# Longer score lead in attention, and an unrolled first layer-norm phase on the vector engine with the second batch's softmax-denominator reciprocal moved into it

A Trainium2 kernel in raw Bass, reviewed for correctness before it was run.

## The reference

~~~python
import numpy as np
import jax
import jax.numpy as jnp
def _softmax(x, axis=-1):
    return jax.nn.softmax(x, axis=axis)
def _gelu(x):
    return jax.nn.gelu(x, approximate=True)
def _silu(x):
    return jax.nn.silu(x)
def _sigmoid(x):
    return jax.nn.sigmoid(x)
def _layernorm(x, axis=-1, eps=1e-05):
    m = jnp.mean(x, axis=axis, keepdims=True)
    v = jnp.var(x, axis=axis, keepdims=True)
    return (x - m) / jnp.sqrt(v + eps)
def _scatter_add(tgt, idx, src, axis=0):
    return tgt.at[idx].add(src)
def _segment_sum(src, seg, n):
    return jax.ops.segment_sum(src, seg, n)
kernel_name = 'mk_seq_postln_d1_jaxref_r4_d1c03f'
def setup_inputs(seed: int=0):
    np.random.seed(seed)
    _w = jnp.asarray
    def _L0_attn_setup():
        import jax, jax.numpy as jnp
        import numpy as np
        B, S, HID = (2, 512, 512)
        NH, NG = (32, 8)
        HD = HID // NH
        KV = HD * NG
        key = jax.random.key(seed)
        ks = jax.random.split(key, 9)
        w = lambda k, shp: jax.random.normal(k, shp, dtype=jnp.float32) * 0.02
        return {'hidden_state': jax.random.normal(ks[0], (B, S, HID), dtype=jnp.float32), 'Wq': w(ks[1], (HID, HID)), 'bq': jnp.zeros((HID,), jnp.float32), 'Wk': w(ks[2], (HID, KV)), 'bk': jnp.zeros((KV,), jnp.float32), 'Wv': w(ks[3], (HID, KV)), 'bv': jnp.zeros((KV,), jnp.float32), 'Wo': w(ks[4], (HID, HID)), 'bo': jnp.zeros((HID,), jnp.float32)}
    _L0_attn_in = _L0_attn_setup()
    def _L0_ffn_setup():
        import jax, jax.numpy as jnp
        import numpy as np
        B, S, H = (1, 256, 512)
        I = 352
        E = 32
        K = 6
        G = 8
        TG = 3
        NSH = 2
        SCALE = 16.0
        C = 96
        def _moe_forward(x3, gate_w, w_gate_up, w_down, ws_gate_up, ws_down):
            b, s, h = x3.shape
            x = x3.reshape(-1, h)
            T = x.shape[0]
            logits = x @ gate_w.T
            grouped = logits.reshape(T, G, E // G)
            group_scores = jnp.max(grouped, axis=-1)
            _, group_idx = jax.lax.top_k(group_scores, TG)
            group_keep = jnp.zeros((T, G), bool).at[jnp.arange(T)[:, None], group_idx].set(True)
            masked = jnp.where(group_keep[..., None], grouped, 0.0)
            scores = masked.reshape(T, E)
            probs = jax.nn.softmax(scores.astype(jnp.float32), axis=-1)
            topk_w, topk_idx = jax.lax.top_k(probs, K)
            topk_w = topk_w * SCALE
            flat_e = topk_idx.reshape(-1)
            tok_idx = jnp.repeat(jnp.arange(T), K)
            oh = jax.nn.one_hot(flat_e, E, dtype=jnp.int32)
            pos = jnp.take_along_axis(jnp.cumsum(oh, axis=0) - 1, flat_e[:, None], axis=1)[:, 0]
            valid = pos < C
            slot = jnp.where(valid, flat_e * C + pos, E * C)
            buf = jnp.zeros((E * C + 1, h), x.dtype).at[slot].set(x[tok_idx])
            xb = buf[:E * C].reshape(E, C, h)
            gu = jnp.einsum('ech,ehf->ecf', xb, w_gate_up)
            g, u = jnp.split(gu, 2, axis=-1)
            act = jax.nn.silu(g) * u
            yb = jnp.einsum('eci,eih->ech', act, w_down)
            yflat = jnp.concatenate([yb.reshape(E * C, h), jnp.zeros((1, h), yb.dtype)], axis=0)
            y_pairs = yflat[slot].reshape(T, K, h)
            out = jnp.einsum('tk,tkh->th', topk_w.astype(x.dtype), y_pairs)
            gu_s = x @ ws_gate_up
            gs, us = jnp.split(gu_s, 2, axis=-1)
            out = out + jax.nn.silu(gs) * us @ ws_down
            return out.reshape(b, s, h)
        key = jax.random.key(seed)
        ks = jax.random.split(key, 6)
        s = 0.02
        return {'hidden_states': jax.random.normal(ks[0], (B, S, H), jnp.float32), 'gate_w': jax.random.normal(ks[1], (E, H), jnp.float32) * s, 'w_gate_up': jax.random.normal(ks[2], (E, H, 2 * I), jnp.float32) * s, 'w_down': jax.random.normal(ks[3], (E, I, H), jnp.float32) * s, 'ws_gate_up': jax.random.normal(ks[4], (H, 2 * I * NSH), jnp.float32) * s, 'ws_down': jax.random.normal(ks[5], (I * NSH, H), jnp.float32) * s}
    _L0_ffn_in = _L0_ffn_setup()
    _d = {'L0_attn_hidden_state': _L0_attn_in['hidden_state'], 'L0_attn_Wq': _L0_attn_in['Wq'], 'L0_attn_bq': _L0_attn_in['bq'], 'L0_attn_Wk': _L0_attn_in['Wk'], 'L0_attn_bk': _L0_attn_in['bk'], 'L0_attn_Wv': _L0_attn_in['Wv'], 'L0_attn_bv': _L0_attn_in['bv'], 'L0_attn_Wo': _L0_attn_in['Wo'], 'L0_attn_bo': _L0_attn_in['bo'], 'L0_ffn_gate_w': _L0_ffn_in['gate_w'], 'L0_ffn_w_gate_up': _L0_ffn_in['w_gate_up'], 'L0_ffn_w_down': _L0_ffn_in['w_down'], 'L0_ffn_ws_gate_up': _L0_ffn_in['ws_gate_up'], 'L0_ffn_ws_down': _L0_ffn_in['ws_down']}
    _x0 = _d['L0_attn_hidden_state']
    _d['L0_attn_hidden_state'] = jax.random.normal(jax.random.fold_in(jax.random.key(seed), 1), (2, 1024, 512), dtype=_x0.dtype)
    del _x0
    return _d
def reference(L0_attn_hidden_state, L0_attn_Wq, L0_attn_bq, L0_attn_Wk, L0_attn_bk, L0_attn_Wv, L0_attn_bv, L0_attn_Wo, L0_attn_bo, L0_ffn_gate_w, L0_ffn_w_gate_up, L0_ffn_w_down, L0_ffn_ws_gate_up, L0_ffn_ws_down):
    def _L0_attn_ref(hidden_state, Wq, bq, Wk, bk, Wv, bv, Wo, bo):
        import jax, jax.numpy as jnp
        import numpy as np
        B, S, HID = (2, 512, 512)
        NH, NG = (32, 8)
        HD = HID // NH
        KV = HD * NG
        bs, seq, _ = hidden_state.shape
        rep = NH // NG
        q = hidden_state @ Wq + bq
        k = hidden_state @ Wk + bk
        v = hidden_state @ Wv + bv
        q = q.reshape(bs, seq, NH, HD).transpose(0, 2, 1, 3)
        k = k.reshape(bs, seq, NG, HD).transpose(0, 2, 1, 3)
        v = v.reshape(bs, seq, NG, HD).transpose(0, 2, 1, 3)
        k = jnp.repeat(k, rep, axis=1)
        v = jnp.repeat(v, rep, axis=1)
        scores = jnp.einsum('bhqd,bhkd->bhqk', q, k) / jnp.sqrt(jnp.float32(HD))
        probs = jax.nn.softmax(scores, axis=-1)
        out = jnp.einsum('bhqk,bhkd->bhqd', probs, v)
        out = out.transpose(0, 2, 1, 3).reshape(bs, seq, HID)
        return out @ Wo + bo
    def _L0_ffn_ref(hidden_states, gate_w, w_gate_up, w_down, ws_gate_up, ws_down):
        import jax, jax.numpy as jnp
        import numpy as np
        B, S, H = (1, 256, 512)
        I = 352
        E = 32
        K = 6
        G = 8
        TG = 3
        NSH = 2
        SCALE = 16.0
        C = 96
        def _moe_forward(x3, gate_w, w_gate_up, w_down, ws_gate_up, ws_down):
            b, s, h = x3.shape
            x = x3.reshape(-1, h)
            T = x.shape[0]
            logits = x @ gate_w.T
            grouped = logits.reshape(T, G, E // G)
            group_scores = jnp.max(grouped, axis=-1)
            _, group_idx = jax.lax.top_k(group_scores, TG)
            group_keep = jnp.zeros((T, G), bool).at[jnp.arange(T)[:, None], group_idx].set(True)
            masked = jnp.where(group_keep[..., None], grouped, 0.0)
            scores = masked.reshape(T, E)
            probs = jax.nn.softmax(scores.astype(jnp.float32), axis=-1)
            topk_w, topk_idx = jax.lax.top_k(probs, K)
            topk_w = topk_w * SCALE
            flat_e = topk_idx.reshape(-1)
            tok_idx = jnp.repeat(jnp.arange(T), K)
            oh = jax.nn.one_hot(flat_e, E, dtype=jnp.int32)
            pos = jnp.take_along_axis(jnp.cumsum(oh, axis=0) - 1, flat_e[:, None], axis=1)[:, 0]
            valid = pos < C
            slot = jnp.where(valid, flat_e * C + pos, E * C)
            buf = jnp.zeros((E * C + 1, h), x.dtype).at[slot].set(x[tok_idx])
            xb = buf[:E * C].reshape(E, C, h)
            gu = jnp.einsum('ech,ehf->ecf', xb, w_gate_up)
            g, u = jnp.split(gu, 2, axis=-1)
            act = jax.nn.silu(g) * u
            yb = jnp.einsum('eci,eih->ech', act, w_down)
            yflat = jnp.concatenate([yb.reshape(E * C, h), jnp.zeros((1, h), yb.dtype)], axis=0)
            y_pairs = yflat[slot].reshape(T, K, h)
            out = jnp.einsum('tk,tkh->th', topk_w.astype(x.dtype), y_pairs)
            gu_s = x @ ws_gate_up
            gs, us = jnp.split(gu_s, 2, axis=-1)
            out = out + jax.nn.silu(gs) * us @ ws_down
            return out.reshape(b, s, h)
        return _moe_forward(hidden_states, gate_w, w_gate_up, w_down, ws_gate_up, ws_down)
    x = L0_attn_hidden_state
    x = _layernorm(x + _L0_attn_ref(x, L0_attn_Wq, L0_attn_bq, L0_attn_Wk, L0_attn_bk, L0_attn_Wv, L0_attn_bv, L0_attn_Wo, L0_attn_bo), axis=-1)
    x = _layernorm(x + _L0_ffn_ref(x, L0_ffn_gate_w, L0_ffn_w_gate_up, L0_ffn_w_down, L0_ffn_ws_gate_up, L0_ffn_ws_down), axis=-1)
    return x
_drawn_inputs = setup_inputs
def setup_inputs(seed=0):
    import zlib
    import numpy as np
    out = dict(_drawn_inputs(seed))
    spreads = {'L0_attn_bq': (0.0, 0.8),
     'L0_attn_bk': (0.0, 2.0),
     'L0_attn_bv': (0.0, 0.292),
     'L0_attn_bo': (0.0, 0.1)}
    factors = {'L0_attn_Wq': 8.0, 'L0_attn_Wk': 8.0, 'L0_attn_Wv': 7.626}
    for name, (base, spread) in spreads.items():
        noise = np.random.default_rng([zlib.crc32(name.encode()), seed]).standard_normal(out[name].shape)
        drawn = base * np.exp(spread * noise) if base else spread * noise
        out[name] = jnp.asarray(drawn.astype(out[name].dtype))
    for name, factor in factors.items():
        out[name] = (out[name] * factor).astype(out[name].dtype)
    return out
~~~

## The kernel before

This version passed the check below.

Parts that the change does not touch are left out, as marked.

~~~python
from contextlib import ExitStack
import concourse.bass as bass
from concourse import mybir
F32 = mybir.dt.float32
BF16 = mybir.dt.bfloat16
I32 = mybir.dt.int32
U32 = mybir.dt.uint32
ALU = mybir.AluOpType
ACT = mybir.ActivationFunctionType
AX = mybir.AxisListType
P = 128
NB, SEQ, H = 2, 1024, 512
T = NB * SEQ
HC = H // P
NH, NG, HD = 32, 8, 16
REP = NH // NG
KV = NG * HD
UNITS = NB * NG
QT = SEQ // P
BLK = 512
NBLK = T // BLK
BT = BLK // P
TT = T // P
TERMS = [(0, 0), (0, 1), (1, 0), (1, 1), (0, 2), (2, 0)]
KR = HD * len(TERMS)
KM = KR + 3
STEPS = 2 * QT
S_PER_STEP = 2
NS = REP * QT // 2
LEAD = 11
E, K, G, TG = 32, 6, 8, 3
C = 96
SCALE = 16.0
I = 352
FT = [(0, 128), (128, 128), (256, 96)]
SI = 704
SFT = [(n * P, min(P, SI - n * P)) for n in range((SI + P - 1) // P)]
NSF = len(SFT)
SLOT_EXPERTS = 2
FIRST_TABLE_STEP = 4
FP, FR = 2, 4
EPS = 1e-5
ROOM = 2048
GR = 4
def build(nc, x, Wq, bq, Wk, bk, Wv, bv, Wo, bo, gate_w, w_gate_up, w_down, ws_gate_up, ws_down, out):
    xf = x.rearrange("b s h -> (b s) h")
    of = out.rearrange("b s h -> (b s) h")
    q_parts = nc.dram_tensor("q_parts", (3, H, T), BF16).ap()
    k_parts = nc.dram_tensor("k_parts", (3, KV, T), BF16).ap()
    o_raw = nc.dram_tensor("o_raw", (UNITS, P, SEQ), F32).ap()
    inv_den = nc.dram_tensor("inv_den", (NB * NH, SEQ), F32).ap()
    x1_rows = nc.dram_tensor("x1_rows", (T, H), F32).ap()
    x1T_blocks = nc.dram_tensor("x1T_blocks", (NBLK, P, HC * BLK), F32).ap()
    total = nc.dram_tensor("total", (T + C, H), F32).ap()
    with ExitStack() as ctx:
        def sb(name, shape, dt, where=ctx):
            return where.enter_context(nc.sbuf_tensor(name, shape, dt))
        def sem(name):
            return ctx.enter_context(nc.semaphore(name))
        pair = [ctx.enter_context(nc.psum_tensor(f"pair{n}", [P, 1024], F32)) for n in range(4)]
        def bank(n):
            return pair[n // 2][:, (n % 2) * 512:(n % 2) * 512 + 512]
        ident = sb("ident", [P, P], F32)
        Wo_sb = sb("Wo_sb", [P, HC, H], F32)
        bo_bc = sb("bo_bc", [P, H], F32)
        gw_rows = sb("gw_rows", [E, H], F32)
        gwT = sb("gwT", [P, HC, E], F32)
        wsgu = sb("wsgu", [P, HC, 2 * SI], F32)
        wsd = sb("wsd", [P, NSF, H], F32)
        eps_col = sb("eps_col", [P, 1], F32)
        den_c = [sb(f"den_c{b}", [P, NH * SEQ // P], F32) for b in range(NB)]
        st1 = ExitStack()
        V_all = sb("V_all", [P, UNITS, QT, 32], F32, st1)
        V_unit = [sb(f"V_unit{k}", [P, QT, 32], F32, st1) for k in range(3)]
        Qa = [sb(f"Qa{k}", [KM, 2, REP, BLK], BF16, st1) for k in range(3)]
        Ka = [sb(f"Ka{k}", [KM, SEQ], BF16, st1) for k in range(3)]
        probs = [sb(f"probs{k}", [P, REP, BLK], F32, st1) for k in range(2)]
        rowmax = [sb(f"rowmax{k}", [P, NS], F32, st1) for k in range(2)]
        max_full = [sb(f"max_full{k}", [NS, P], F32, st1) for k in range(2)]
        max_rest = sb("max_rest", [NS, P], F32, st1)
        max_split = [sb(f"max_split{k}", [NS, 3, P], BF16, st1) for k in range(2)]
        o_sb = [sb(f"o_sb{k}", [P, BLK], F32, st1) for k in range(2)]
        sb("room", [P, ROOM], F32, st1)
        Wq_sb = sb("Wq_sb", [P, HC, H], F32, st1)
        Wk_sb = sb("Wk_sb", [P, HC, KV], F32, st1)
        Wv_sb = sb("Wv_sb", [P, HC, KV], F32, st1)
        bias_in = sb("bias_in", [P, HC + 1], F32, st1)
        bias_qk = sb("bias_qk", [P, HC + 1], F32, st1)
        bv_bc = sb("bv_bc", [P, KV], F32, st1)
        x_in = [sb(f"x_in{k}", [P, BT, H], F32, st1) for k in range(2)]
        xT = [sb(f"xT{k}", [P, HC, BLK], F32, st1) for k in range(2)]
        qk_full = [sb(f"qk_full{k}", [P, BLK], F32, st1) for k in range(2)]
        qk_rest = [sb(f"qk_rest{k}", [P, BLK], F32, st1) for k in range(2)]
        qk_split = [sb(f"qk_split{k}", [P, 3, BLK], BF16, st1) for k in range(2)]
        st1.close()
        st2 = ExitStack()
        logits = sb("logits", [P, TT, E], F32, st2)
        masked = sb("masked", [P, TT, E], F32, st2)
        gmax = sb("gmax", [P, TT, G], F32, st2)
        top8 = sb("top8", [P, TT, 8], F32, st2)
        r_gt = sb("r_gt", [P, TT, E], F32, st2)
        r_eq = sb("r_eq", [P, TT, E], F32, st2)
        r_cum = sb("r_cum", [P, TT, E], F32, st2)
        n_gt = sb("n_gt", [P, TT], F32, st2)
        keep_g = sb("keep_g", [P, TT, G], F32, st2)
        sel = sb("sel", [P, TT, E], F32, st2)
        sel_bf = sb("sel_bf", [P, TT, E], BF16, st2)
        seg8 = sb("seg8", [P, TT, G], F32, st2)
        seg16 = sb("seg16", [P, E, TT], F32, st2)
        seg32 = sb("seg32", [P, TT, E], F32, st2)
        zsum = sb("zsum", [P, TT], F32, st2)
        weight = sb("weight", [P, TT, E], F32, st2)
        tile_count = sb("tile_count", [P, E, TT], F32, st2)
        tile_cum = sb("tile_cum", [P, E, TT], F32, st2)
        slot_of = sb("slot_of", [P, E, TT], BF16, st2)
        before = sb("before", [P, P], BF16, st2)
        all_ones = sb("all_ones", [P, P], BF16, st2)
        iota_c = sb("iota_c", [P, TT, C], BF16, st2)
        facts = sb("facts", [P, E, TT, 6], BF16, st2)
        onehot = [sb(f"onehot{k}", [P, TT, C], BF16, st2) for k in range(2)]
        spare_row = sb("spare_row", [C, 1], F32, st2)
        table = sb("table", [C, E, 6], F32, st2)
        slot_w = sb("slot_w", [C, E], F32, st2)
        slot_src = sb("slot_src", [C, E], F32, st2)
        slot_src_i = sb("slot_src_i", [C, E], I32, st2)
        slot_dst_i = sb("slot_dst_i", [C, E], I32, st2)
        src_i = [sb(f"src_i{k}", [C, 1], I32, st2) for k in range(GR)]
        dst_i = [sb(f"dst_i{k}", [C, 1], I32, st2) for k in range(GR)]
        w_col = [sb(f"w_col{k}", [C, 1], F32, st2) for k in range(GR)]
        zero_rows = sb("zero_rows", [C, H], F32, st2)
        st3 = ExitStack()
        pre1 = [sb(f"pre1_{k}", [P, H], F32, st3) for k in range(2)]
        stats1 = [sb(f"stats1_{k}", [P, 6], F32, st3) for k in range(2)]
        mv1 = [sb(f"mv1_{k}", [P, 2], F32, st3) for k in range(2)]
        std1 = [sb(f"std1_{k}", [P, 2], F32, st3) for k in range(2)]
        x1_out = [sb(f"x1_out{k}", [P, BT, H], F32, st3) for k in range(2)]
        x1T = [sb(f"x1T{k}", [P, HC, BLK], F32, st3) for k in range(2)]
        logitT = [sb(f"logitT{k}", [P, P], F32, st3) for k in range(2)]
        num = [sb(f"num{k}", [P, HC, BLK], F32, st3) for k in range(2)]
        inv = [sb(f"inv{k}", [P, HC, BLK], F32, st3) for k in range(2)]
        x_res = [sb(f"x_res{k}", [P, BT, H], F32, st3) for k in range(2)]
        st3.close()
        st6 = ExitStack()
        wgu = [sb(f"wgu{k}", [P, HC, 2 * I], F32, st6) for k in range(2)]
        wd = [sb(f"wd{k}", [P, len(FT), H], F32, st6) for k in range(2)]
        xg = [sb(f"xg{k}", [C, H], F32, st6) for k in range(GR)]
        xgT = [sb(f"xgT{k}", [P, HC, C], F32, st6) for k in range(2)]
        e_sig = [sb(f"e_sig{k}", [P, len(FT), C], F32, st6) for k in range(2)]
        e_hid = [sb(f"e_hid{k}", [P, len(FT), C], F32, st6) for k in range(2)]
        e_out = [sb(f"e_out{k}", [C, H], F32, st6) for k in range(2)]
        st4 = ExitStack()
        sx = [sb(f"sx{k}", [P, HC, BLK], F32, st4) for k in range(2)]
        sx_rows = sb("sx_rows", [P, BT, H], F32, st4)
        s_sig = [sb(f"s_sig{k}", [P, BLK], F32, st4) for k in range(2)]
        s_hid = sb("s_hid", [P, NSF, BLK], F32, st4)
        s_sum = [sb(f"s_sum{k}", [P, BT, H], F32, st4) for k in range(2)]
        st4.close()
        st7 = ExitStack()
        wgu += [sb(f"wgu{k}", [P, HC, 2 * I], F32, st7) for k in range(2, GR)]
        wd += [sb(f"wd{k}", [P, len(FT), H], F32, st7) for k in range(2, GR)]
# ... lines 161 to 280 left out
        JOBS = HC + 1
        EARLY = NBLK // NB
        EARLY_TILES = S_PER_STEP * LEAD
        SKIPPED = (NBLK - EARLY) * (2 * JOBS + BT) - EARLY_TILES
# ... lines 285 to 289 left out
        def project_sync(sp):
            sp.dma_start(x_in[0][:], xf[0:BLK, :].rearrange("(t p) h -> p t h", p=P)).then_inc(x_loaded[0], 16)
            for dst, src in ((Wq_sb, Wq), (Wk_sb, Wk), (Wv_sb, Wv)):
                sp.dma_start(dst[:], src.rearrange("(c p) n -> p c n", p=P)).then_inc(w_loaded, 16)
            with nc.allow_non_contiguous_dma(reason="biases as columns"):
                sp.dma_start(bias_in[:, 0:HC], bq.rearrange("(c p) -> p c", p=P)).then_inc(w_loaded, 16)
                sp.dma_start(bias_in[:, HC:HC + 1], bk.rearrange("(c p) -> p c", p=P)).then_inc(w_loaded, 16)
# ... lines 297 to 316 left out
        def project_pool(pool):
# ... lines 318 to 325 left out
            for k in range(3):
                nc.gpsimd.memset(Ka[k][KR:KM, :], -1.0).then_inc(consts_made, 1)
                pool.wait_ge(consts_made, 3 + k)
            with pool.Fori(0, NB) as i:
                for m in range(2 * JOBS):
                    pool.wait_ge(rest_ready, 2 * JOBS * i + m + 3)
# ... lines 332 to 470 left out
        LOADS = 48 * len(TERMS)
        def by_units(eng, emit):
            emit(0, 0, 0)
            with eng.Fori(0, 4) as r:
                for j in range(3):
                    emit(3 * r + 1 + j, (1 + j) % 3, r + (1 + j) // 3)
            for u in range(13, UNITS):
                emit(u, u % 3, u // 3)
        def attend_sync(sp):
            for k in range(2):
                sp.wait_ge(parts_stored[k], 16 * (JOBS * NB + 1))
            def max_to_rows(u, qb, buf):
                sp.wait_ge(max_ready, 2 * u + qb + 3)
# ... lines 484 to 581 left out
        def stream_half(pe, u, buf, round_, j):
            i = j // 2
            rest = S_PER_STEP * (STEPS - LEAD)
            if i < rest:
                score_half(pe, 2 * u + 1, buf, NS + NS - rest + i, j % 2, round_)
# ... lines 587 to 593 left out
        def attend_tensor(pe):
# ... lines 595 to 615 left out
            def emit(u, buf, round_):
# ... lines 617 to 628 left out
                def stream(s, a):
                    if not final or s < STEPS - LEAD:
                        stream_half(pe, u, buf, round_, 2 * S_PER_STEP * s + a)
                for s in range(STEPS):
# ... lines 633 to 643 left out
                    stream(s, 3)
                    if final and s == STEPS - LEAD:
                        turn_max(pe, 2 * u + 1, 1, last=True)
                    if final and s > STEPS - LEAD:
                        i = s - (STEPS - LEAD) - 1
                        if i == 0:
                            pe.wait_ge(max_kept, 2 * UNITS)
# ... lines 651 to 655 left out
        def attend_vector(dve):
# ... lines 657 to 664 left out
            maxima(2, 0)
            with dve.Fori(1, UNITS - 2) as u:
                maxima(2 * u + 1, 1)
                maxima(2 * u + 2, 0)
            invert_den(dve, 0)
            for g in range(2 * UNITS - 3, 2 * UNITS):
                maxima(g, g % 2)
            keep_max(dve, 2 * UNITS - 1, 1, pair[0])
        def reduce_tile(dve, g, qb, n, tile):
            dve.wait_ge(s_ready, NS * g + n + 1)
            nc.vector.tensor_reduce(rowmax[qb][:, n:n + 1], tile[:], AX.X, ALU.max).then_inc(s_reduced, 1)
        def keep_max(dve, g, qb, tile):
            dve.wait_ge(max_turned, g + 3)
            dve.wait_ge(max_ready, g + 1)
            nc.vector.tensor_copy(max_full[qb][:], tile[0:NS, 0:P]).then_inc(max_kept, 1)
        def attend_scalar(act):
            for qb in range(2):
                act.sem_inc(o_stored[qb], 16)
            def copy_o(u, qb):
                act.wait_ge(pv_done, STEPS * u + QT * (qb + 1))
                act.wait_ge(o_stored[qb], 16 * u + 16)
                nc.scalar.activation(o_sb[qb][:], bank(7), ACT.Copy).then_inc(o_copied, 1)
            def emit(u, buf, _):
                first = known(u, 0)
                for s in range(STEPS):
                    if not (first and s < 2):
                        act.wait_ge(pv_done, STEPS * u + s - 1)
                    for h in range(REP):
                        n = REP * s + h
                        act.wait_ge(st_ready, REP * STEPS * u + n + 1)
                        nc.scalar.activation(probs[s % 2][:, h, :], bank(4 + (buf + n) % 3), ACT.Exp).then_inc(exp_done, 1)
                        if s == 0 and h == 2 and not first:
                            copy_o(u - 1, 1)
                        if s == QT and h == 2:
                            copy_o(u, 0)
            by_units(act, emit)
            copy_o(UNITS - 1, 1)
        heads = o_raw.rearrange("u (h r) n -> (u h) r n", h=REP)
        def load_den(eng, b):
            for qb in range(2):
                eng.wait_ge(o_stored[qb], 16 * NG * (b + 1) + 16)
            eng.dma_start(den_c[b][:], heads[b * NH:(b + 1) * NH, HD, :].rearrange("h (j n) -> h j n", j=P // NH))\
               .then_inc(den_loaded, 16)
        def store_inv(eng, b):
            eng.wait_ge(den_inv, b + 1)
            eng.dma_start(inv_den[b * NH:(b + 1) * NH, :].rearrange("h (j n) -> h j n", j=P // NH), den_c[b][:])\
               .then_inc(inv_stored, 16)
        def invert_den(dve, b):
            dve.wait_ge(den_loaded, 16 * (b + 1))
            nc.vector.reciprocal(den_c[b][:], den_c[b][:]).then_inc(den_inv, 1)
        def load_mix(sp, b, k):
            if b > 0:
                sp.wait_ge(y_done, BT * (NB * (b - 1) + k) + 3 * BT)
            sp.wait_ge(inv_stored, 16 * b + 16)
            for c in range(HC):
                rows = slice(b * NH + 8 * c, b * NH + 8 * c + 8)
                tok = slice(k * BLK, (k + 1) * BLK)
                sp.dma_start(num[k][:, c, :], heads[rows, 0:HD, tok]).then_inc(nd_loaded[k], 16)
                sp.dma_start(inv[k][:, c, :], inv_den[rows, tok].rearrange("h (a n) -> h a n", a=1).broadcast_to([8, HD, BLK]))\
                  .then_inc(nd_loaded[k], 16)
            blk = NB * b + k
            if b > 0:
                sp.wait_ge(pre_done, BT * (NB * (b - 1) + k) + 3 * BT)
            sp.dma_start(x_res[k][:], xf[blk * BLK:(blk + 1) * BLK, :].rearrange("(t p) h -> p t h", p=P))\
              .then_inc(res_loaded[k], 16)
        def mix_sync(sp):
            load_den(sp, 1)
            store_inv(sp, 1)
            for k in range(2):
                load_mix(sp, 1, k)
        ND = 16 * HC * 2
        def mix_piece(pool, b, i):
            k, i = i // (HC + BT), i % (HC + BT)
            if i < HC:
                pool.wait_ge(nd_loaded[k], ND * b + ND)
                nc.gpsimd.tensor_tensor(num[k][:, i, :], num[k][:, i, :], inv[k][:, i, :], ALU.mult).then_inc(mix_in, 1)
            else:
                pool.wait_ge(res_loaded[k], 16 * b + 16)
                pool.wait_ge(w2_loaded, 80)
                nc.gpsimd.tensor_tensor(x_res[k][:, i - HC, :], x_res[k][:, i - HC, :], bo_bc[:], ALU.add).then_inc(res_ready, 1)
        def mix_pool(pool):
            for i in range(2 * (HC + BT)):
                mix_piece(pool, 1, i)
        def project_part(pe, blk, k, t, c):
            if c == 0:
                if t == 0:
                    pe.wait_ge(mix_in, HC * blk + HC)
                pe.wait_ge(pre_done, BT * blk + t + 2 * BT - 1)
            mm = nc.tensor.matmul(bank(t % 2), num[k][:, c, t * P:(t + 1) * P], Wo_sb[:, c, :],
                                  start=(c == 0), stop=(c == HC - 1))
            if c == HC - 1:
                mm.then_inc(y_done, 1)
        def mix_tensor(pe):
            pe.sem_inc(logit_done, 1)
            pe.wait_ge(o_copied, 2 * UNITS)
            pe.wait_ge(gw_ready, 1)
            def turn_tile(blk, k, t):
                pe.wait_ge(x1_done, BT * blk + t + 1)
                pe.wait_ge(x1T_kept, BT * blk + t + 1)
                for c in range(HC):
                    last = nc.tensor.transpose(bank(2 + t % 2)[:, c * P:(c + 1) * P], x1_out[k][:, t, c * P:(c + 1) * P], ident[:])
                last.then_inc(x1_turned, 1)
            def block_logits(b, k):
                blk = 2 * b + k
                pe.wait_ge(x1T_kept, BT * blk + BT + 2)
                pe.wait_ge(logitT_kept, blk + 1)
                for c in range(HC):
                    for t in range(BT):
                        last = nc.tensor.matmul(bank(4)[E * t:E * t + E, k * P:(k + 1) * P], gwT[:, c, :],
                                                x1T[k][:, c, t * P:(t + 1) * P], start=(c == 0), stop=(c == HC - 1),
                                                tile_position=(0, E * t))
                last.then_inc(logitT_done, 1)
            def turn_logits(b, k):
                pe.wait_ge(logitT_kept, 2 * b + k + 3)
                if k == 0:
                    pe.wait_ge(logit_kept, b + 1)
                last = nc.tensor.transpose(bank(5)[:, k * P:(k + 1) * P], logitT[k][:], ident[:])
                if k == 1:
                    last.then_inc(logit_done, 1)
            def project_next(b, t):
                for c in range(HC):
                    project_part(pe, 2 * b + t // BT, t // BT, t % BT, c)
            for b in range(NB):
                for t in range(2 * BT):
                    if t + 2 < 2 * BT:
                        project_next(b, t + 2)
                    elif b + 1 < NB:
                        project_next(b + 1, t + 2 - 2 * BT)
                    turn_tile(2 * b + t // BT, t // BT, t % BT)
                    if t == BT:
                        block_logits(b, 0)
                    if t == BT + 1:
                        turn_logits(b, 0)
                block_logits(b, 1)
                turn_logits(b, 1)
        def mix_vector(dve):
            dve.sem_inc(pre_done, 2 * BT)
            dve.sem_inc(logit_kept, 1)
            invert_den(dve, 1)
            with dve.Fori(0, NB) as b:
                for k in range(2):
                    blk = 2 * b + k
                    dve.wait_ge(res_ready, BT * blk + BT)
                    dve.wait_ge(x1_stored[k], 16 * b + 16)
                    for t in range(BT):
                        n = BT * blk + t
                        dve.wait_ge(y_done, n + 2 * BT + 1)
                        nc.vector.tensor_tensor(pre1[t % 2][:], bank(t % 2), x_res[k][:, t, :], ALU.add).then_inc(pre_done, 1)
                        dve.wait_ge(pre_done, n + 2 * BT + 1)
                        nc.vector.bn_stats(stats1[t % 2][:], pre1[t % 2][:]).then_inc(stats_done, 1)
                        dve.wait_ge(stats_done, n + 1)
                        settle(dve)
                        nc.vector.bn_aggr(mv1[t % 2][:], stats1[t % 2][:]).then_inc(mv_done, 1)
                        dve.wait_ge(std_done, n + 1)
                        nc.vector.reciprocal(std1[t % 2][:, 1:2], std1[t % 2][:, 0:1]).then_inc(inv_done, 1)
                        dve.wait_ge(inv_done, n + 1)
                        nc.vector.tensor_scalar(x1_out[k][:, t, :], pre1[t % 2][:], mv1[t % 2][:, 0:1], std1[t % 2][:, 1:2],
                                                ALU.subtract, ALU.mult).then_inc(x1_done, 1)
                dve.wait_ge(logit_done, b + 2)
                nc.vector.tensor_copy(logits[:, bass.ds(2 * BT * b, 2 * BT), :],
                                      bank(5)[:, 0:2 * BT * E].rearrange("p (t e) -> p t e", t=2 * BT)).then_inc(logit_kept, 1)
        def mix_scalar(act):
            act.sem_inc(x1T_kept, 2)
            act.sem_inc(logitT_kept, 2)
            for k in range(2):
                act.sem_inc(x1_stored[k], 16)
                act.sem_inc(x1T_stored[k], 16)
            act.wait_ge(consts_made, 5)
            with act.Fori(0, NB) as b:
                for k in range(2):
                    blk = 2 * b + k
                    def std(t):
                        n = BT * blk + t
                        act.wait_ge(mv_done, n + 1)
                        nc.scalar.activation(std1[t % 2][:, 0:1], mv1[t % 2][:, 1:2], ACT.Sqrt, bias=eps_col[:],
                                             scale=1.0).then_inc(std_done, 1)
                    def keep(t):
                        n = BT * blk + t
                        act.wait_ge(x1_turned, n + 1)
                        if t == 0:
                            act.wait_ge(x1T_stored[k], 16 * b + 16)
                        nc.scalar.activation(x1T[k][:, :, t * P:(t + 1) * P],
                                             bank(2 + t % 2).rearrange("p (c n) -> p c n", c=HC), ACT.Copy).then_inc(x1T_kept, 1)
                    def keep_logits(k):
                        act.wait_ge(logitT_done, 2 * b + k + 1)
                        act.wait_ge(logit_done, b + 1)
                        nc.scalar.activation(logitT[k][:], bank(4)[:, k * P:(k + 1) * P], ACT.Copy).then_inc(logitT_kept, 1)
                    std(0)
                    for t in range(BT):
                        if t + 1 < BT:
                            std(t + 1)
                        keep(t)
                        if k == 1 and t == 0:
                            keep_logits(0)
                    if k == 1:
                        keep_logits(1)
                    act.wait_ge(x1_done, BT * blk + BT)
                    act.dma_start(x1_rows[bass.ds(blk * BLK, BLK), :].rearrange("(t p) h -> p t h", p=P),
                                  x1_out[k][:]).then_inc(x1_stored[k], 16)
                    act.wait_ge(x1T_kept, BT * blk + BT + 2)
                    act.dma_start(x1T_blocks[bass.ds(blk, 1), :, :].rearrange("a p n -> (a p) n"),
                                  x1T[k][:].rearrange("p c n -> p (c n)")).then_inc(x1T_stored[k], 16)
        def route_pool(pool):
            pool.wait_ge(pv_done, STEPS * UNITS)
            pool.wait_ge(mix_in, HC * NBLK)
            nc.gpsimd.memset(seg8[:], 1.0).then_inc(rp_step, 1)
            nc.gpsimd.memset(seg32[:], 1.0).then_inc(rp_step, 1)
            nc.gpsimd.memset(seg16[:], 1.0).then_inc(rp_step, 1)
            nc.gpsimd.memset(all_ones[:], 1.0).then_inc(rp_step, 1)
            pool.wait_ge(rp_step, 4)
            nc.gpsimd.memset(seg8[:, :, 0:1], 0.0).then_inc(r_consts, 1)
            nc.gpsimd.memset(seg32[:, :, 0:1], 0.0).then_inc(r_consts, 1)
            nc.gpsimd.memset(seg16[:, :, 0:1], 0.0).then_inc(r_consts, 1)
            nc.gpsimd.affine_select(out=before[:], in_=all_ones[:], compare_op=ALU.is_gt, fill=0.0, base=0,
                                    pattern=[[1, P]], channel_multiplier=-1).then_inc(r_consts, 1)
            nc.gpsimd.iota(iota_c[:], pattern=[[0, TT], [1, C]], base=0, channel_multiplier=0,
                           allow_small_or_imprecise_dtypes=True).then_inc(r_consts, 1)
            nc.gpsimd.iota(facts[:, :, :, 0:1], pattern=[[0, E], [0, TT], [0, 1]], base=0, channel_multiplier=1,
                           allow_small_or_imprecise_dtypes=True).then_inc(r_consts, 1)
            nc.gpsimd.iota(facts[:, :, :, 1:2], pattern=[[0, E], [1, TT], [0, 1]], base=0, channel_multiplier=0,
                           allow_small_or_imprecise_dtypes=True).then_inc(r_consts, 1)
            nc.gpsimd.memset(facts[:, :, :, 5:6], 1.0).then_inc(r_consts, 1)
            nc.gpsimd.iota(spare_row[:], pattern=[[0, 1]], base=T, channel_multiplier=1,
                           allow_small_or_imprecise_dtypes=True).then_inc(r_consts, 1)
            nc.gpsimd.memset(zero_rows[:], 0.0).then_inc(spare_zero, 1)
            pool.wait_ge(spare_zero, 1)
            pool.dma_start(total[T:T + C, :], zero_rows[:]).then_inc(spare_stored, 16)
        def route_vector(dve):
            count = [0]
            def link(ins):
                count[0] += 1
                ins.then_inc(r_step, 1)
                dve.wait_ge(r_step, count[0])
            def bc(ap, n):
                return ap.rearrange("p (t a) -> p t a", a=1).broadcast_to([P, TT, n])
            def choose(dst, values, width, nth, seg):
                for t in range(TT):
                    last = nc.vector.max(out=top8[:, t, :], in_=values[:, t, :])
                link(last)
                thr = top8[:, :, nth - 1:nth].broadcast_to([P, TT, width])
                gt, eq, cum = r_gt[:, :, 0:width], r_eq[:, :, 0:width], r_cum[:, :, 0:width]
                if width < E:
                    flat = lambda x: x[:].rearrange("p t e -> p (t e)")[:, 0:TT * width].rearrange("p (t e) -> p t e", t=TT)
                    gt, eq, cum = flat(r_gt), flat(r_eq), flat(r_cum)
                link(nc.vector.tensor_tensor(gt, values[:], thr, ALU.is_gt))
                link(nc.vector.tensor_tensor(eq, values[:], thr, ALU.is_equal))
                link(nc.vector.tensor_reduce(n_gt[:], gt, AX.X, ALU.add))
                link(nc.vector.tensor_tensor_scan(cum.rearrange("p t e -> p (t e)"), seg[:].rearrange("p t e -> p (t e)"),
                                                  eq.rearrange("p t e -> p (t e)"), 0.0, ALU.mult, ALU.add))
                link(nc.vector.tensor_tensor(cum, cum, bc(n_gt[:], width), ALU.add))
                link(nc.vector.tensor_scalar(cum, cum, float(nth), None, ALU.is_le))
                link(nc.vector.tensor_tensor(cum, cum, eq, ALU.mult))
                link(nc.vector.tensor_tensor(dst, cum, gt, ALU.add))
            dve.wait_ge(logit_kept, NB + 1)
            dve.wait_ge(r_consts, 9)
            link(nc.vector.tensor_reduce(gmax[:].rearrange("p t g -> p (t g)"),
                                         logits[:].rearrange("p t (g e) -> p (t g) e", g=G), AX.X, ALU.max))
            choose(keep_g[:], gmax, G, TG, seg8)
            link(nc.vector.tensor_tensor(masked[:].rearrange("p t (g e) -> p (t g) e", g=G),
                                         logits[:].rearrange("p t (g e) -> p (t g) e", g=G),
                                         keep_g[:].rearrange("p t (g a) -> p (t g) a", a=1).broadcast_to([P, TT * G, E // G]),
                                         ALU.mult))
            choose(sel[:], masked, E, K, seg32)
            nc.vector.tensor_copy(sel_bf[:], sel[:]).then_inc(sel_ready, 1)
            link(nc.vector.tensor_tensor(masked[:], masked[:], top8[:, :, 0:1].broadcast_to([P, TT, E]), ALU.subtract))
            nc.vector.tensor_copy(r_eq[:, 0, 0:1], r_gt[:, 0, 0:1]).then_inc(r_diff, 1)
            shared_hidden(dve, 0, 0)
            dve.wait_ge(r_exp, 1)
            link(nc.vector.tensor_reduce(zsum[:], weight[:], AX.X, ALU.add))
            link(nc.vector.reciprocal(zsum[:], zsum[:]))
            link(nc.vector.tensor_tensor(weight[:], weight[:], bc(zsum[:], E), ALU.mult))
            link(nc.vector.scalar_tensor_tensor(out=weight[:], in0=weight[:], scalar=SCALE, in1=sel[:],
                                                op0=ALU.mult, op1=ALU.mult))
            wT = weight[:].rearrange("p t e -> p e t")
            restT = r_gt[:].rearrange("p t e -> p e t")
            link(nc.vector.tensor_copy(facts[:, :, :, 2], wT))
            link(nc.vector.tensor_tensor(restT, wT, facts[:, :, :, 2], ALU.subtract))
            link(nc.vector.tensor_copy(facts[:, :, :, 3], restT))
            link(nc.vector.tensor_tensor(facts[:, :, :, 4], restT, facts[:, :, :, 3], ALU.subtract))
            dve.wait_ge(counts_done, 1)
            cnt = bank(7).rearrange("p (t e) -> p e t", t=TT)
            link(nc.vector.tensor_copy(tile_count[:], cnt))
            link(nc.vector.tensor_tensor_scan(tile_cum[:].rearrange("p e t -> p (e t)"), seg16[:].rearrange("p e t -> p (e t)"),
                                              tile_count[:].rearrange("p e t -> p (e t)"), 0.0, ALU.mult, ALU.add))
            link(nc.vector.tensor_tensor(tile_cum[:], tile_cum[:], tile_count[:], ALU.subtract))
            dve.wait_ge(pos_done, 1)
            link(nc.vector.tensor_tensor(tile_cum[:], bank(6).rearrange("p (t e) -> p e t", t=TT), tile_cum[:], ALU.add))
            link(nc.vector.scalar_tensor_tensor(out=tile_cum[:], in0=tile_cum[:], scalar=1.0,
                                                in1=sel[:].rearrange("p t e -> p e t"), op0=ALU.add, op1=ALU.mult))
# ... lines 954 to 965 left out
        def shared_sync(sp):
# ... lines 967 to 977 left out
            load_T(1)
            sp.wait_ge(logit_done, NB + 1)
            sp.wait_ge(x1_done, TT)
            for k in range(2):
                sp.wait_ge(x1_stored[k], 16 * (NB + 1))
                sp.wait_ge(x1T_stored[k], 16 * (NB + 1))
            load_rows(0)
            for e in range(2):
# ... lines 986 to 1024 left out
        TABLES_MADE = FIRST_TABLE_STEP + E // SLOT_EXPERTS
# ... lines 1026 to 1094 left out
        SLOT_STEPS = 7
# ... lines 1096 to 1102 left out
        def by_rounds(eng, emit):
            rounds = E // GR
            for k in range(GR):
                emit(k, k, 0)
            with eng.Fori(1, rounds - 1) as r:
                for k in range(GR):
                    emit(GR * r + k, k, r)
            for k in range(GR):
                emit(E - GR + k, k, rounds - 1)
        def experts_sync(sp):
# ... lines 1113 to 1125 left out
            for k in range(2):
                sp.wait_ge(s_stored[k], 16 * (NB + 1))
            by_rounds(sp, emit)
        def experts_pool(pool):
            pool.wait_ge(slots_ready, SLOT_STEPS)
            for k in range(2):
                pool.wait_ge(x1_stored[k], 16 * (NB + 1))
            def col(a, e):
                return a[:, e:e + 1] if isinstance(e, int) else a[:, bass.ds(e, 1)]
# ... lines 1135 to 1167 left out
            for k in range(2):
                pool.wait_ge(s_stored[k], 16 * (NB + 1))
            pool.wait_ge(spare_stored, 16)
            by_rounds(pool, emit)
# ... lines 1172 to 1260 left out
        def finish_sync(sp):
            sp.wait_ge(scattered, 16 * E)
            sp.wait_ge(s_added, TT + BT)
            with sp.Fori(0, NB) as b:
                for k in range(FR):
                    n = FR * b + k
# ... lines 1267 to 1269 left out
            for k in range(FR):
                sp.wait_ge(f_stored[k], 16 * (NB + 1))
        def finish_vector(dve):
            with dve.Fori(0, NB) as b:
                def stats(k):
                    n = FR * b + k
# ... lines 1276 to 1296 left out
        def finish_scalar(act):
            act.sem_inc(f_odd, FR)
            for k in range(FR):
                act.sem_inc(f_stored[k], 16)
            with act.Fori(0, NB) as b:
                def deviation(k):
                    n = FR * b + k
# ... lines 1304 to 1371 left out
_INS = ["L0_attn_hidden_state", "L0_attn_Wq", "L0_attn_bq", "L0_attn_Wk", "L0_attn_bk", "L0_attn_Wv", "L0_attn_bv",
        "L0_attn_Wo", "L0_attn_bo", "L0_ffn_gate_w", "L0_ffn_w_gate_up", "L0_ffn_w_down", "L0_ffn_ws_gate_up",
        "L0_ffn_ws_down"]
def kernel(**inputs):
    import numpy as np
    import concourse.bacc as bacc
    from concourse.bass_utils import run_bass_kernel_spmd as run
    nc = bacc.Bacc("TRN2", target_bir_lowering=False, num_devices=1)
    arrays, args = {}, []
    for name in _INS:
        a = np.ascontiguousarray(inputs[name])
        arrays[f"in_{name}"] = a
        args.append(nc.dram_tensor(f"in_{name}", a.shape, mybir.dt.from_np(a.dtype), kind="ExternalInput").ap())
    args.append(nc.dram_tensor("out_0", (NB, SEQ, H), F32, kind="ExternalOutput").ap())
# ... lines 1386 to 1388 left out
~~~

## The change

The change raises `LEAD` from 11 to 12, so the score tiles and row maxima of the next unit run one step further ahead of the probability and value work. It also unrolls the `mix_vector` loop over the two batches. The reciprocal of batch 1's denominators now runs after the third tile of block 0 instead of ahead of everything. The vector engine can then normalise the first tiles of batch 0 while the last attention outputs are stored and their denominators come back.

~~~diff
--- before.py
+++ after.py
@@ -26,9 +26,9 @@
 KM = KR + 3
 STEPS = 2 * QT
 S_PER_STEP = 2
 NS = REP * QT // 2
-LEAD = 11
+LEAD = 12
 E, K, G, TG = 32, 6, 8, 3
 C = 96
 SCALE = 16.0
 I = 352
@@ -799,10 +799,9 @@
                 turn_logits(b, 1)
         def mix_vector(dve):
             dve.sem_inc(pre_done, 2 * BT)
             dve.sem_inc(logit_kept, 1)
-            invert_den(dve, 1)
-            with dve.Fori(0, NB) as b:
+            for b in range(NB):
                 for k in range(2):
                     blk = 2 * b + k
                     dve.wait_ge(res_ready, BT * blk + BT)
                     dve.wait_ge(x1_stored[k], 16 * b + 16)
@@ -819,8 +818,10 @@
                         nc.vector.reciprocal(std1[t % 2][:, 1:2], std1[t % 2][:, 0:1]).then_inc(inv_done, 1)
                         dve.wait_ge(inv_done, n + 1)
                         nc.vector.tensor_scalar(x1_out[k][:, t, :], pre1[t % 2][:], mv1[t % 2][:, 0:1], std1[t % 2][:, 1:2],
                                                 ALU.subtract, ALU.mult).then_inc(x1_done, 1)
+                        if n == 2:
+                            invert_den(dve, 1)
                 dve.wait_ge(logit_done, b + 2)
                 nc.vector.tensor_copy(logits[:, bass.ds(2 * BT * b, 2 * BT), :],
                                       bank(5)[:, 0:2 * BT * E].rearrange("p (t e) -> p t e", t=2 * BT)).then_inc(logit_kept, 1)
         def mix_scalar(act):
~~~

## The check

The check is the build for the chip, then a run in the instruction-level simulator with its race detector on. The run must end, and the outputs must be finite and agree with the reference within bounds. The ways it can end:

A. it passes
B. a data race: two accesses to the same memory (SBUF, PSUM or DRAM) that nothing orders, a PSUM bank conflict among them
C. a semaphore race: a wait that different increments can meet, or an increment or clear that is not ordered with a wait and can change what the wait sees
D. deadlock or hang: instructions wait on each other for ever, whether the build finds the cycle, the simulator stops, or the run times out
E. NaN or inf turns up in an output or on the way
F. wrong values: finite, but they differ from the reference by more than the check allows
G. a read of memory that was never written or still holds another tile's data, or an access out of bounds
H. the build refuses the kernel: no space, an operand or instruction that the hardware rules do not allow, or a check of the builder such as low-precision accumulation
I. the chip stops the program with an error

## The review, before the run

**LEAD.**
- `EARLY_TILES` goes from 22 to 24 and `SKIPPED` from 28-22=6 to 28-24=4, still non-negative.
- `rest` goes from 10 to 8, still even and below `NS`=16, so the alternation of score tiles keeps its parity. The sum 8+24 is the 32 tiles of a unit.
- In the last unit, streaming now ends before s=4 and the branch `s > STEPS - LEAD` covers s=5..15. That is eleven steps where there were ten, still opened by `pe.wait_ge(max_kept, 2 * UNITS)`.
- Code that uses `EARLY_TILES` is partly hidden. A wait met one step earlier could stall for ever, but nothing visible suggests it.

**Unrolling.** `n`, `blk` and `b` become Python integers, and `n == 2` holds exactly once (b=0, k=0, t=2). `bass.ds(2 * BT * b, 2 * BT)` accepts an integer. Increments per tile are unchanged.

**Deadlock around `invert_den(dve, 1)`.**
- It waits for `den_loaded` 32, which needs `load_den(sp, 1)`, which needs all `o_stored`. None of these needs tile 3 of the mix.
- `den_inv` 2 feeds only `store_inv(sp, 1)` and the batch 1 loads. Blocks 0 and 1 use batch 0 data. No cycle.

**PSUM banks 0 and 1.** Tile 2's projection waits for `pre_done` 9, which is 8 plus tile 0's read. Safe.

**What the old position ordered.** `st1` is closed before `st2` and `st3` are allocated, so mix buffers lie on attention buffers. The old first wait on `den_loaded` put every mix write behind `o_stored[qb]` at 16*8*2+16=272, that is, behind every store out of `o_sb`. Tiles 0, 1 and 2 now run without it. Byte offsets from the start of `st1`, small tensors padded to 32 bytes:
- `V_all` 0, `V_unit` 16384, `Qa` 19456, `Ka` 44032, `probs` 50176, `rowmax` 66560, `max_full` 66688, `max_split` 68224, `o_sb[0]` 69760, `o_sb[1]` 71808 to 73856.
- `st2` ends near 46368. Then `pre1` runs to 50464, small statistics to 50656, `x1_out` to 67040, and `x1T[0]` 67040 to 75232.

Pairs that overlap:
- `pre1` over `Ka[1]` and `Ka[2]`: the last unit uses buffer 15%3=0, and `y_done` follows the earlier PE reads. Safe.
- `pre1[1]`, the statistics and `x1_out` over `probs`: DVE waits for `x1_stored[k]`, which ACT raises after `copy_o(UNITS - 1, 1)` has waited for `pv_done` 256. Safe.
- `x1T[0]` over `max_split`: its copy into the query rows must land before the last unit's probabilities. Safe.
- `x1T[0]` over `o_sb[0]` and `o_sb[1]`: **not closed.** `keep(0)` writes four 512-byte runs per partition, 2048 bytes apart. They include about 71136..71648 in `o_sb[0]` and 73184..73696 in `o_sb[1]`. Different padding shifts the runs, but any 2048-byte buffer inside `x1T[0]` contains such a run.

**Searching for an order on that last pair.**
- The reader is the DMA that stores the last unit's `o_sb`.
- ACT's last wait on it is `act.wait_ge(o_stored[qb], 16 * u + 16)` with u=15. That is 256, the initial 16 plus fifteen stores; the sixteenth needs 272.
- `keep(0)` waits for `x1_turned` 1 and `x1T_stored` 16. The latter is ACT's own initial credit.
- PE's `turn_tile` waits for `x1_done` 1 and, earlier, `o_copied` 32. That means copied into `o_sb`, not read out by the DMA.
- DVE's tile 0 waits for `res_ready`, `x1_stored`, `y_done`, `std_done` and its own steps. None carries the last store.
- `x1_done` 3 also fires before the moved call, so `keep(1)` and `keep(2)` are exposed too. Only `keep(3)` lies behind `den_loaded`.

The Trainium skill's "DMA: Bandwidth & Descriptors" makes the full completion semaphore the proof that a DMA has finished; `o_copied` is not that. The store would probably finish first in time, but no semaphore says so.

**Numerics.** Same operations on the same values. Nothing new is read uninitialised.

Least trusted place: `invert_den(dve, 1)` at `n == 2`, for what it no longer orders between the last `o_sb` stores and ACT's first `x1T[0]` writes.

Chances: A 17%, B 70%, C 3%, D 6%, E 0.5%, F 1.5%, G 1%, H 0.5%, I 0.5%.

Forecast: B

## The result

The version failed with a data race.

~~~text
RaceCondition: Single-core race (core 0)
WRITE(x1T0) without proper synchronization with prior op READ(o_sb0) that updates o_stored0 to 272, but this WRITE only waited on o_stored0 >= 256. The prior op is SDMA packets on HWDGE queue of SP (qSPDynamicHW) engines 0,1,2,3,4,5,6,7,8,9,10,11,12,13,14,15 (#470 on engine 0).
Prior Instruction I-597 :  SP DMACopy wait:S[o_copied]>=31 out=[dt.float32@o_raw_set+1966080:[[1024, 128], [1, 512]]] in=[dt.float32@o_sb0_set:[[512, 128], [1, 512]]] queue=qSPDynamicHW mode=Copy oob_is_err=True cce_op=AluOpType.bypass single_packet=False ant_dge_precooked=True  update:S[o_stored0]+=16
Current Instruction I-8404 : ACT Activation wait:S[x1T_stored0]>=R[Activation_tmp_8401] out=[dt.float32@x1T0_set:[[2048, 128], [512, 4], [1, 128]]] in=[dt.float32@pair1_set:[[1024, 128], [1, 512]], 0, 1, 0] func=ActivationFunctionType.Copy  update:S[x1T_kept]++1
~~~

## The repair

A later version passed the same check. Against the failing version:

~~~diff
--- before.py
+++ after.py
@@ -822,18 +822,20 @@
                         if n == 2:
                             invert_den(dve, 1)
                 dve.wait_ge(logit_done, b + 2)
                 nc.vector.tensor_copy(logits[:, bass.ds(2 * BT * b, 2 * BT), :],
                                       bank(5)[:, 0:2 * BT * E].rearrange("p (t e) -> p t e", t=2 * BT)).then_inc(logit_kept, 1)
         def mix_scalar(act):
             act.sem_inc(x1T_kept, 2)
             act.sem_inc(logitT_kept, 2)
             for k in range(2):
+                act.wait_ge(o_stored[k], 16 * (UNITS + 1))
+            for k in range(2):
                 act.sem_inc(x1_stored[k], 16)
                 act.sem_inc(x1T_stored[k], 16)
             act.wait_ge(consts_made, 5)
             with act.Fori(0, NB) as b:
                 for k in range(2):
                     blk = 2 * b + k
                     def std(t):
                         n = BT * blk + t
                         act.wait_ge(mv_done, n + 1)
~~~

## Why

**The fault.** `mix_vector` lost its opening `invert_den(dve, 1)`. The call now sits under `if n == 2:`, after the third tile's `tensor_scalar`. That call made the reciprocal, and it was also the only visible link between the last stores out of `o_sb` and the first mix writes of DVE and ACT.

**The old order.** `load_den(sp, 1)` waits for `o_stored[qb]` at 16·8·2+16 = 272 on both halves, then loads the denominators. The load brings `den_loaded` to 32, and `invert_den(dve, 1)` waits for that. Every DVE compute instruction of the mix stood behind this wait. So did `x1_done`, PE's transposes (`x1_turned`) and ACT's `keep`.

**The new order.** The memory is shared because `st1.close()` comes before the `st2` and `st3` allocations. By the offsets in the review, `x1T[0]` covers 67040 to 75232 and `o_sb[0]` covers 69760 to 71808. The third run of `keep(0)`, 71136 to 71648, lies inside `o_sb[0]`. The tool confirms that the two overlap, though not the exact offsets.

1. For u=15, qb=0, ACT's `copy_o` waits for `o_stored[0]` at 16·15+16 = 256, fills `o_sb[0]` and raises `o_copied` to 2·15+1 = 31.
2. SP's store (I-597) waits for `o_copied` 31 and writes at `o_raw` offset 1966080 = 15·128·1024, which is unit 15. It reads `o_sb0` and will bring `o_stored0` to 272.
3. DVE finishes tile 0 without a wait for `den_loaded` 32. PE needs `o_copied` 32 and `x1_done` 1, and turns the tile. Neither wait says that the store has finished reading.
4. ACT writes `x1T0` (I-8404).

The printed destination has no column offset and the source is the start of `pair1`, so the write is t=0, k=0. It belongs to trip b=0: in trip b=1 the turn of tile 8 needs `x1_done` 9, which lies behind the moved call.

ACT's newest knowledge of that semaphore is therefore 256 where 272 is needed, which is the message. By the code, `keep(1)` and `keep(2)` were exposed too, and so was `o_sb[1]`. The tool printed only the one pair.

**The repair.** In `mix_scalar`, these lines do the work:

`for k in range(2):`
`act.wait_ge(o_stored[k], 16 * (UNITS + 1))`

16·17 = 272 is the initial credit plus all sixteen stores of each half. ACT now waits for the very DMAs that read `o_sb`, before any of its mix writes.

The lines stand ahead of the credits `act.sem_inc(x1_stored[k], 16)`. DVE waits on those credits before tile 0, so DVE's mix writes are ordered as well. This is a cure and not a silencing: it waits for completion of the reader itself. It adds no cycle: the repaired version ran to its end, and the wait printed on the store is for `o_copied`, which ACT's `copy_o` calls raise in the attention phase.

**What the repair keeps.** The passing version keeps `LEAD = 12`, the Python loop over `b` and the late `invert_den(dve, 1)`. The unrolling matters here in that it makes `n == 2` a build-time test.

**Not settled.** Putting `invert_den(dve, 1)` back at the head of `mix_vector`, with the other edits kept, was not run. No run shows whether the `x1T0` write ever reached bytes that the store had not yet read.

## On a chip

It could do harm: a store still reading `o_sb` would carry `x1T` values into unit 15's rows of `o_raw`, giving wrong outputs in batch 1. The Trainium skill's "DMA: Bandwidth & Descriptors" supports this in that only the full semaphore count shows a DMA to be done. By the code `o_sb[0]` is filled about half a unit before the phase ends, so for it the overlap may seldom or never occur in time; `o_sb[1]` is filled only at the end of the phase. Nothing shown measures either.

## The review in hindsight

The review was right, down to the pair of buffers and the two counts. The deciding step was asking what the removed wait had ordered besides its own data: "The old first wait on `den_loaded` put every mix write behind `o_stored[qb]` at 16*8*2+16=272". That holds for the mix writes of DVE and ACT, which are the ones at issue. The review then laid the closed `st1` buffers under the new ones by byte offset and followed each wait of `keep(0)` back through PE and DVE. It found 256 known against 272 needed, and noted that `o_copied` 32 means filled, not read out.

There is a gap. By its own offsets and the order of allocation `x1T[0]` and `x1_out[1]` also lie over `rowmax`, `max_full` and `max_rest`, and the list of overlapping pairs leaves those out. The failing run printed only the one pair, so it does not clear these; the repaired version passes with the same layout.

## What to carry to other kernels

When a wait is moved later or removed, list everything that stood behind it, not only the data it names: a wait at the head of a phase may be what orders all the reuse of an earlier phase's memory. Where buffers share bytes after a pool is closed, find the last readers and writers of the old buffer. If one of them is a DMA, look for its full completion count in the history of the new writer; the Trainium skill's "DMA: Bandwidth & Descriptors" takes no partial count as proof. A semaphore that says the buffer was filled does not say that it was read out.
